# A change to a kernel

A Trainium2 kernel in Tile for eight cores. Each change is traced through the code before it is run; then its result is given, and at the end why.

## The inputs

From the reference program:

~~~python
kernel_name = 'mk_hybrid_d1_jaxref_r8_fc5d6f'
~~~

The reference program's inputs, by name, type and shape, before any split over the cores:

~~~text
L0_attn_a_x: bfloat16 [1, 2048, 128]
L0_attn_a_adaptive_scale: bfloat16 [16]
L0_attn_a_Wq: bfloat16 [1024, 128]
L0_attn_a_bq: bfloat16 [1024]
L0_attn_a_Wk: bfloat16 [1024, 128]
L0_attn_a_bk: bfloat16 [1024]
L0_attn_a_Wv: bfloat16 [1024, 128]
L0_attn_a_bv: bfloat16 [1024]
L0_attn_a_Wo: bfloat16 [128, 1024]
L0_attn_a_bo: bfloat16 [128]
L0_attn_a_gamma: bfloat16 [128]
L0_attn_a_beta: bfloat16 [128]
L0_attn_b_w_aq: bfloat16 [128, 8, 128]
L0_attn_b_w_ak: bfloat16 [128, 8, 128]
L0_attn_b_w_av: bfloat16 [128, 8, 128]
L0_attn_b_w_ao: bfloat16 [8, 128, 128]
L0_ffn_W1: bfloat16 [128, 512]
L0_ffn_b1: bfloat16 [512]
L0_ffn_W2: bfloat16 [512, 128]
L0_ffn_b2: bfloat16 [128]
~~~

## The kernel

This version passes the check below. Parts that the changes do not touch are left out, as marked.

~~~python
import math
import ml_dtypes
import numpy as np
import concourse.bass as bass
from concourse import masks, mybir
F32 = mybir.dt.float32
BF = mybir.dt.bfloat16
I32 = mybir.dt.int32
ACT = mybir.ActivationFunctionType
OP = mybir.AluOpType
AX = mybir.AxisListType
# ... lines 12 to 20 stand in the diff
NEG = -1e30
def input_shard_spec():
    eight = ("core_a", "core_b", "hbm")
    return {
        "L0_attn_a_Wq": (eight, None),
        "L0_attn_a_Wk": (eight, None),
        "L0_attn_a_Wv": (eight, None),
        "L0_attn_a_bq": (eight,),
        "L0_attn_a_adaptive_scale": (eight,),
        "L0_attn_b_w_aq": (None, eight, None),
        "L0_attn_b_w_ak": (None, eight, None),
        "L0_attn_b_w_av": (None, eight, None),
    }
class _Step:
# ... lines 35 to 41 stand in the diff
class _Planner:
    HOP = 0.18
    def __init__(self, res, cost):
        self.free = {}
        self.res = {k: [0.0] * n for k, n in res.items()}
        self.events = {}
        self.tasks = []
        self.cost = cost
        self.count = 0
        self.now = 0.0
    def add(self, gen, prio, ready=None):
        t = {"gen": gen, "prio": prio, "ready": self.now if ready is None else ready, "eng": None, "id": self.count, "bank": None}
        self.count += 1
        self._advance(t, None)
    def _advance(self, t, msg):
# ... lines 57 to 62 left out
        if t not in self.tasks:
            self.tasks.append(t)
    def _plan(self, t):
        st = t["step"]
        ready = t["ready"]
        for e in st.need:
            if e not in self.events:
                return None
            ready = max(ready, self.events[e] + self.HOP)
        banks = [()]
        for r in st.acq:
            banks = [b + (x,) for b in banks for x in r.split("|")]
        best = None
        for i, bank in enumerate(banks):
            at, ok = ready, True
            for r in set(bank):
                n, f = bank.count(r), sorted(self.res[r])
                if len(f) < n:
                    ok = False
                    break
                at = max(at, f[n - 1])
            if not ok:
# ... lines 85 to 91 stand in the diff
    def run(self):
        while self.tasks:
            plans = [(p, t) for p, t in ((self._plan(t), t) for t in self.tasks) if p is not None]
            assert plans, "no step can start"
            p0, t0 = min(plans, key=lambda x: (x[0][1], x[1]["prio"], x[1]["id"]))
            cand = [(p, t) for p, t in plans if p[2] == p0[2] and p[1] <= p0[1] + 0.12]
            (k, b, e, bank), t = min(cand, key=lambda x: (x[1]["prio"], x[1]["id"]))
            st = t["step"]
            for r in bank:
                f = sorted(self.res[r])
                f.pop(0)
# ... lines 103 to 109 stand in the diff
            for r in st.rel:
                self.res[t["bank"] if r == "bank" else r].append(end + self.HOP)
            for ev in st.fire:
                self.events[ev] = end
            self._advance(t, (e, bank))
def _rope_tables():
    half = 64
    f = np.power(10000.0, -np.arange(half, dtype=np.float64) / half)
# ... lines 118 to 127 left out
def _emit(tc, ins, outs):
    nc = tc.nc
    out = outs[0][:, :, :]
    g = lambda k: ins[k][tuple(slice(None) for _ in ins[k].shape)]
    x2 = g("L0_attn_a_x").rearrange("b n d -> (b n) d")
    out2 = out.rearrange("b n d -> (b n) d")
# ... lines 134 to 136 left out
    with (
        tc.sbuf_pool(name="cst", bufs=1) as cst,
        tc.sbuf_pool(name="big", bufs=1) as big,
        tc.sbuf_pool(name="wk", bufs=2) as wk,
        tc.sbuf_pool(name="pp", bufs=6) as pp,
        tc.psum_pool(name="ps", bufs=3) as ps,
    ):
        def s_ps():
            return ps.tile([128, 1024], F32, name="s_ps", tag="s", bufs=3)
        def m_ps(shape, dt):
            return ps.tile(shape, dt, name="m_ps", tag="m", bufs=1)
        def av_ps(shape):
# ... lines 149 to 159 stand in the diff
        sc2 = cst.tile([128, 2], BF, name="sc2")
        bq = cst.tile([128, 1], BF, name="bq")
        nc.scalar.dma_start(out=wkk[:], in_=g("L0_attn_a_Wk"))
        nc.scalar.dma_start(out=wq[:], in_=g("L0_attn_a_Wq"))
        nc.scalar.dma_start(out=sc2[:], in_=g("L0_attn_a_adaptive_scale").unsqueeze(0).to_broadcast([128, 2]))
        nc.scalar.dma_start(out=bq[:], in_=g("L0_attn_a_bq").unsqueeze(1))
        nc.scalar.dma_start(out=wv[:], in_=g("L0_attn_a_Wv"))
        ident = cst.tile([128, 128], BF, name="ident")
        masks.make_identity(nc, ident[:])
        half = cst.tile([128, 4], F32, name="half")
        nc.gpsimd.memset(half[:], -0.5)
        ones_r = cst.tile([1, 128], BF, name="ones_r")
        nc.gpsimd.memset(ones_r[:], 1.0)
        VA = big.tile([128, 16, 2, 65], BF, name="VA")
        nc.gpsimd.memset(VA[:, :, :, 64:65], 1.0)
        def load(name, shape, src, eng=nc.sync):
            t = cst.tile(shape, BF, name=name)
            eng.dma_start(out=t[:], in_=src)
            return t
        wo = load("wo", [128, 1024], g("L0_attn_a_Wo"))
        bo = load("bo", [1, 128], g("L0_attn_a_bo").unsqueeze(0))
        bv = cst.tile([128, 8], BF, name="bv")
        with nc.allow_non_contiguous_dma(reason="1024 biases onto partitions, once"):
# ... lines 183 to 199 stand in the diff
        wak = load("wak", [128, 128], g("L0_attn_b_w_ak").rearrange("m h d -> m (h d)"))
        wav = load("wav", [128, 128], g("L0_attn_b_w_av").rearrange("m h d -> m (h d)"))
        wao = load("wao", [128, 8, 128], g("L0_attn_b_w_ao").rearrange("h d m -> d h m"))
        cosT = load("cosT", [128, N], cos_d[:, :])
        sinT = load("sinT", [128, N], sin_d[:, :])
        xn = big.tile([128, 16, 128], BF, name="xn")
        xnT = big.tile([128, N], BF, name="xnT")
        QT = big.tile([128, N], BF, name="QT")
        KT = big.tile([128, N], BF, name="KT")
        QB = big.tile([128, N], BF, name="QB")
# ... lines 210 to 235 stand in the diff
        phase = {"a": True}
        def cost(e):
            if e == "act":
                return 1.2 if phase["a"] else 0.3
            return 0.0
        plan = _Planner({"s": 3, "m": 1, "av": 1, "p": 20, "pb": 6}, cost)
        EV = ("dve", "act")
        def bank_tile(bank, shape, dt):
            if bank == "m":
                return m_ps(shape, dt)
            w = shape[1] * (shape[2] if len(shape) > 2 else 1)
            t = s_ps()[:]
            if dt == BF:
                t = t.bitcast(BF)
            t = t[: shape[0], 0:w]
            return t if len(shape) == 2 else t.rearrange("p (a b) -> p a b", a=shape[1])
        def MS():
            return "m" if phase["a"] else "m|s"
        def copy(e, dst, src):
            (nc.scalar.copy if e == "act" else nc.vector.tensor_copy)(dst, src)
        def ev_dur(n):
            return 0.07 + 0.00105 * n
        def first_weights():
            for w, d, k in ((wkk, wkT, "wk"), (wq, wqT, "wq"), (wv, wvT, "wv")):
                yield _Step("pe", 0.12, acq="m")
                tp = m_ps([128, 128], BF)
                nc.tensor.transpose(tp[:], w[:], ident[:])
                yield _Step("act", 0.17, rel="m", fire=[k])
                nc.scalar.copy(d[:], tp[:])
        def scales():
            yield _Step("dve", 0.3, fire=["asc"])
            nc.vector.tensor_scalar(asc8[0:64, :], sc2[0:64, 0:1], 0.125, None, op0=OP.mult)
            nc.vector.tensor_scalar(asc8[64:128, :], sc2[64:128, 1:2], 0.125, None, op0=OP.mult)
            nc.vector.tensor_tensor(bqs[:], bq[:], asc8[:], op=OP.mult)
        def late_weights():
            for k in range(2):
                yield _Step("pe", 0.45, acq="m")
                tp = m_ps([128, 4, 128], BF)
                for i in range(4):
                    j = 4 * k + i
# ... lines 276 to 287 stand in the diff
                nc.gpsimd.tensor_scalar(d[:, 0:64], s[:, 64:128], -1.0, None, op0=OP.mult)
# ... lines 289 to 295 stand in the diff
            yield _Step("dve", 0.85)
            st = wk.tile([128, 4, 6], F32, name="st4", bufs=4)
            for t in range(4):
                nc.vector.bn_stats(st[:, t, :], xt[:, 4 * b + t, :])
            yield _Step("dve", 0.65)
            sm = wk.tile([128, 4], F32, name="sm4", bufs=4)
            df = wk.tile([128, 4], F32, name="df4", bufs=4)
            m2 = wk.tile([128, 4], F32, name="m24", bufs=4)
            nc.vector.tensor_tensor(df[:], st[:, :, 1], st[:, :, 4], op=OP.subtract)
            nc.vector.tensor_tensor(m2[:], st[:, :, 2], st[:, :, 5], op=OP.add)
            nc.vector.tensor_tensor(sm[:], st[:, :, 1], st[:, :, 4], op=OP.add)
            nc.vector.tensor_tensor(df[:], df[:], df[:], op=OP.mult)
            nc.vector.tensor_scalar(m2[:], m2[:], 1.0 / 128, EPS, op0=OP.mult, op1=OP.add)
            nc.vector.tensor_scalar(sm[:], sm[:], 0.5, None, op0=OP.mult)
            nc.vector.scalar_tensor_tensor(m2[:], df[:], 0.25, m2[:], op0=OP.mult, op1=OP.add)
            yield _Step("pool", 1.0)
            rs = wk.tile([128, 4], F32, name="rs4", bufs=4)
            nc.gpsimd.tensor_tensor(rs[:], m2[:], half[:], op=OP.pow)
            if b == 0:
                yield _Step("dve", 0.53)
                nb = wk.tile([128, 4], F32, name="nb4", bufs=1)
                nc.vector.scalar_tensor_tensor(nb[:, 2:4], sm[:, 2:4], -1.0, rs[:, 2:4], op0=OP.mult, op1=OP.mult)
                for t in range(2):
                    nc.vector.tensor_scalar(xn[:, t, :], xt[:, t, :], sm[:, t : t + 1], rs[:, t : t + 1], op0=OP.subtract, op1=OP.mult)
# ... lines 320 to 325 left out
            blk = slice(512 * b, 512 * b + 512)
            yield _Step("pe", 0.45, acq="m")
            tp = m_ps([128, 4, 128], BF)
            for t in range(4):
                nc.tensor.transpose(tp[:, t, :], xn[:, 4 * b + t, :], ident[:])
            e, _ = yield _Step("act", 0.5, rel="m", fire=[("x", b)])
            copy(e, xnT[:, blk], tp[:].rearrange("p t f -> p (t f)"))
            if b == 0:
                yield _Step("pe", 0.8, acq="s", need=["wk", "wq"])
                kq = s_ps()
                nc.tensor.matmul(kq[:, 512:1024], wqT[:], xnT[:, blk], start=True, stop=True)
                nc.tensor.matmul(kq[:, 0:512], wkT[:], xnT[:, blk], start=True, stop=True)
                yield _Step("dve", 0.6, rel="s", need=["asc"], fire=[("k", 0), ("q", 0)])
                nc.vector.tensor_scalar(QT[:, blk], kq[:, 512:1024], asc8[:], bqs[:], op0=OP.mult, op1=OP.add)
                nc.scalar.copy(KT[:, blk], kq[:, 0:512])
            else:
                _, bank = yield _Step("pe", 0.4, acq="s|m", need=["wk"])
                kq = bank_tile(bank[0], [128, 512], F32)
                nc.tensor.matmul(kq[:, 0:512], wkT[:], xnT[:, blk], start=True, stop=True)
                e, _ = yield _Step("act", 0.5, rel="bank", fire=[("k", b)])
                copy(e, KT[:, blk], kq[:, 0:512])
        def v_block(b):
            yield _Step("pe", 0.45, acq="m", need=["wv", ("x", b)])
            vp = m_ps([128, 4, 2, 64], F32)
            for t in range(4):
                nc.tensor.matmul(vp[:, t, :, :].rearrange("p h d -> p (h d)"), xnT[:, 512 * b + 128 * t : 512 * b + 128 * t + 128], wvT[:], start=True, stop=True)
            yield _Step("dve", 0.62, rel="m", fire=[("v", b)])
            nc.vector.tensor_copy(VA[:, 4 * b : 4 * b + 4, :, 0:64], vp[:])
        def late_q(b):
            yield _Step("pe", 0.4, acq="m", need=["wq", ("x", b)])
            qp = m_ps([128, 512], F32)
            nc.tensor.matmul(qp[:], wqT[:], xnT[:, 512 * b : 512 * b + 512], start=True, stop=True)
# ... lines 358 to 446 stand in the diff
                cc.wait_inc(cc.sems[0], inc, acquire=[dst])
        def gather(dst, src):
            with tc.collective(replica_groups=GROUPS, shared_outs=[dst], sems=1) as cc:
                inc = cc.remote_dma_broadcast_einops(dst, src, remote_sem=cc.sems[0], repeat="R p f -> S p R f")
                cc.wait_inc(cc.sems[0], inc, acquire=[dst])
        def exchange(dst, src, c):
            if c == LAST:
                gather(dst[:], src[:])
# ... lines 455 to 486 stand in the diff
                yield from to_T(zR[:, t0 : t0 + n], z, c)
            else:
# ... lines 489 to 630 stand in the diff
            plan.add(prep_a(b), 1 + b, 2.3 + 0.2 * b)
# ... lines 632 to 652 stand in the diff
~~~

## The check

Each version is built for the chip and then run in the instruction-level simulator with its race detector on. The run must end, and the outputs must be finite and agree with the reference within bounds. A version can fail by a data race, a semaphore race, a deadlock, NaN or inf, wrong values, a read of memory that it has not written, or a refusal by the build. The simulator fills memory that was never written with NaN and refuses most reads of bytes that still belong to an earlier tile. Tile gives a tile its slot at its first write; tiles of one tag take their slots in the order in which the code first writes them, while other ready work may be reordered; a deadlock over slots is found when the kernel is built.

## Change 1, to the kernel above

~~~diff
--- before.py
+++ after.py
@@ -12,9 +12,9 @@
 EPS = 1e-5
 N = 2048
 GROUPS = [list(range(8))]
-CHUNKS = [(0, 1024, 128, 1), (1024, 512, 64, 1), (1536, 256, 32, 1), (1792, 256, 128, 2)]
+CHUNKS = [(0, 1024, 128), (1024, 512, 64), (1536, 384, 48), (1920, 128, 128)]
 LAST = len(CHUNKS) - 1
-SUB = 256
+SUBS = [(2 * i, 2) for i in range(7)] + [(14, 1), (15, 1)]
 SHIFT = 70.0
 RL_LO = math.exp(-80.0)
 RL_HI = math.exp(70.0)
@@ -35,7 +35,7 @@
     __slots__ = ("engs", "dur", "acq", "rel", "need", "fire")
     def __init__(self, engs, dur, acq=(), rel=(), need=(), fire=()):
         self.engs = (engs,) if isinstance(engs, str) else tuple(engs)
-        self.dur = dur
+        self.dur = tuple(dur) if isinstance(dur, (tuple, list)) else (dur,) * len(self.engs)
         self.acq = (acq,) if isinstance(acq, str) else tuple(acq)
         self.rel = (rel,) if isinstance(rel, str) else tuple(rel)
         self.need, self.fire = tuple(need), tuple(fire)
@@ -85,7 +85,7 @@
                 continue
             for e in st.engs:
                 b = max(self.free.get(e, 0.0), at + (self.HOP if t["eng"] not in (None, e) else 0.0))
-                k = b + (self.cost(e) if len(st.engs) > 1 else 0.0) + 0.05 * i
+                k = b + (self.cost(e) + st.dur[st.engs.index(e)] if len(st.engs) > 1 else 0.0) + 0.05 * i
                 if best is None or k < best[0]:
                     best = (k, b, e, bank)
         return best
@@ -103,7 +103,7 @@
                 self.res[r] = f
             if bank:
                 t["bank"] = bank[0]
-            end = b + st.dur
+            end = b + st.dur[st.engs.index(e)]
             self.now = b
             self.free[e] = end
             t["ready"], t["eng"] = end, e
@@ -149,11 +149,13 @@
             return ps.tile(shape, F32, name="av_ps", tag="av", bufs=1)
         nc.scalar.preload_act_table(ACT.Exp)
         xt = big.tile([128, 16, 128], BF, name="xt")
-        for b in range(4):
+        for b in range(3):
             nc.sync.dma_start(
                 out=xt[:, 4 * b : 4 * b + 4, :].rearrange("p (k t) d -> p k t d", k=2),
                 in_=x2[512 * b : 512 * b + 512, :].rearrange("(k p t) d -> p k t d", k=2, t=2),
             )
+        nc.sync.dma_start(out=xt[:, 12:14, :], in_=x2[1536:1792, :].rearrange("(p t) d -> p t d", t=2))
+        nc.sync.dma_start(out=xt[:, 14:16, :], in_=x2[1792:2048, :].rearrange("(t p) d -> p t d", t=2))
         wq = cst.tile([128, 128], BF, name="wq")
         wkk = cst.tile([128, 128], BF, name="wkk")
         wv = cst.tile([128, 128], BF, name="wv")
@@ -183,17 +185,16 @@
             nc.sync.dma_start(out=bv[:], in_=g("L0_attn_a_bv").rearrange("(s p) -> p s", p=128))
         pid = nc.sync.partition_id()
         xo = []
-        for c, (t0, n, r, nt) in enumerate(CHUNKS):
-            t = cst.tile([128, nt, 128], BF, name=f"xo{c}")
-            if nt == 1:
-                nc.sync.dma_start(out=t[:r, 0, :], in_=x2[bass.ds(pid * r + t0, r), :])
-            else:
-                nc.sync.dma_start(out=t[:], in_=x2[t0 : t0 + n, :].rearrange("(j p) d -> p j d", p=128))
+        for c, (t0, n, r) in enumerate(CHUNKS):
+            t = cst.tile([128, 128], BF, name=f"xo{c}")
+            nc.sync.dma_start(out=t[:r, :], in_=x2[t0 : t0 + n, :] if c == LAST else x2[bass.ds(pid * r + t0, r), :])
             xo.append(t)
         gam = load("gam", [128, 128], g("L0_attn_a_gamma").unsqueeze(0).to_broadcast([128, 128]))
         bet = load("bet", [128, 128], g("L0_attn_a_beta").unsqueeze(0).to_broadcast([128, 128]))
         w1 = load("w1", [128, 512], g("L0_ffn_W1"))
-        b1 = load("b1", [1, 512], g("L0_ffn_b1").unsqueeze(0))
+        b1 = cst.tile([128, 4], BF, name="b1")
+        with nc.allow_non_contiguous_dma(reason="512 biases onto partitions, once"):
+            nc.sync.dma_start(out=b1[:], in_=g("L0_ffn_b1").rearrange("(i p) -> p i", p=128))
         w2 = load("w2", [128, 4, 128], g("L0_ffn_W2").rearrange("(i p) m -> p i m", p=128))
         b2 = load("b2", [1, 128], g("L0_ffn_b2").unsqueeze(0))
         waq = load("waq", [128, 128], g("L0_attn_b_w_aq").rearrange("m h d -> m (h d)"))
@@ -210,26 +211,28 @@
         KB = big.tile([128, N], BF, name="KB")
         VB = big.tile([128, 16, 129], BF, name="VB")
         zR = big.tile([128, N], BF, name="zR")
-        rlA = big.tile([128, 8, 4], F32, name="rlA")
-        rlB = big.tile([128, 8, 2], F32, name="rlB")
-        veA = big.tile([128, LAST + 2], F32, name="veA")
+        rlA = big.tile([128, 32], F32, name="rlA")
+        rlB = big.tile([128, 16], F32, name="rlB")
+        vrA = big.tile([128, LAST + 1, 2], F32, name="vrA")
         aT = [big.tile([128, c[1]], BF, name=f"aT{i}") for i, c in enumerate(CHUNKS)]
-        aR = [big.tile([128, 8, c[2] * c[3]], BF, name=f"aR{i}") for i, c in enumerate(CHUNKS)]
+        aR = [big.tile([128, 8, c[2]], BF, name=f"aR{i}") for i, c in enumerate(CHUNKS)]
         zT = [big.tile([128, c[2]], BF, name=f"zT{i}") for i, c in enumerate(CHUNKS[:LAST])]
         oT = [big.tile([128, c[1]], BF, name=f"oT{i}") for i, c in enumerate(CHUNKS)]
-        oR = [big.tile([128, 8, c[2] * c[3]], BF, name=f"oR{i}") for i, c in enumerate(CHUNKS)]
-        fS = [big.tile([128, c[3], 128], BF, name=f"fS{i}") for i, c in enumerate(CHUNKS)]
+        oR = [big.tile([128, 8, c[2]], BF, name=f"oR{i}") for i, c in enumerate(CHUNKS)]
+        fS = [big.tile([128, 128], BF, name=f"fS{i}") for i, c in enumerate(CHUNKS)]
         fR = [big.tile([128, 8, 128], BF, name=f"fR{i}") for i in range(LAST)]
-        xnO = [cst.tile([128, c[3], 128], F32, name=f"xnO{i}") for i, c in enumerate(CHUNKS)]
-        xbO = [cst.tile([128, c[3], 128], F32, name=f"xbO{i}") for i, c in enumerate(CHUNKS)]
-        x2O = [cst.tile([128, c[3], 128], F32, name=f"x2O{i}") for i, c in enumerate(CHUNKS)]
+        xnO = [cst.tile([128, 128], F32, name=f"xnO{i}") for i, c in enumerate(CHUNKS)]
+        xbO = [cst.tile([128, 128], F32, name=f"xbO{i}") for i, c in enumerate(CHUNKS)]
+        x2O = [cst.tile([128, 128], F32, name=f"x2O{i}") for i, c in enumerate(CHUNKS)]
+        rowB = cst.tile([128, 2, 128], F32, name="rowB")
+        b1n = cst.tile([128, 4], BF, name="b1n")
         wqT = cst.tile([128, 128], BF, name="wqT")
         wkT = cst.tile([128, 128], BF, name="wkT")
         wvT = cst.tile([128, 128], BF, name="wvT")
         asc8 = cst.tile([128, 1], F32, name="asc8")
         bqs = cst.tile([128, 1], F32, name="bqs")
         woT = cst.tile([128, 8, 128], BF, name="woT")
-        brow = cst.tile([1, 128], BF, name="brow")
+        brow = cst.tile([1, 2, 128], BF, name="brow")
         waqs = cst.tile([128, 128], BF, name="waqs")
         waks = cst.tile([128, 128], BF, name="waks")
         maskn = cst.tile([128, 128], BF, name="maskn")
@@ -276,12 +279,21 @@
                     nc.tensor.transpose(tp[:, i, :], wo[:, 128 * j : 128 * j + 128], ident[:])
                 yield _Step("dve", 0.6, rel="m")
                 nc.vector.tensor_copy(woT[:, 4 * k : 4 * k + 4, :], tp[:])
-            yield _Step("pe", 0.8, acq="m")
-            bp = m_ps([1, 128], F32)
+            yield _Step("pe", 0.9, acq="m")
+            bp = m_ps([1, 2, 128], F32)
             for i in range(8):
-                nc.tensor.matmul(bp[:], bv[:, i : i + 1], woT[:, i, :], start=(i == 0), stop=(i == 7))
-            yield _Step("dve", 0.2, rel="m", fire=["wo"])
-            nc.vector.tensor_tensor(brow[:], bp[:], bo[:], op=OP.add)
+                nc.tensor.matmul(bp[:, 0, :], bv[:, i : i + 1], woT[:, i, :], start=(i == 0), stop=(i == 7), skip_group_check=True)
+            for i in range(4):
+                nc.tensor.matmul(bp[:, 1, :], b1[:, i : i + 1], w2[:, i, :], start=(i == 0), stop=(i == 3), skip_group_check=True)
+            yield _Step("dve", 0.5, rel="m")
+            nc.vector.tensor_tensor(brow[:, 0, :], bp[:, 0, :], bo[:], op=OP.add)
+            nc.vector.tensor_tensor(brow[:, 1, :], bp[:, 1, :], b2[:], op=OP.add)
+            nc.vector.tensor_scalar(b1n[:], b1[:], -1.0, None, op0=OP.mult)
+            yield _Step("pe", 0.4, acq="m")
+            bb = m_ps([128, 256], F32)
+            nc.tensor.matmul(bb[:], ones_r[:], brow[:].rearrange("p a b -> p (a b)"), start=True, stop=True)
+            yield _Step("dve", 0.34, rel="m", fire=["wo"])
+            nc.vector.tensor_copy(rowB[:].rearrange("p a b -> p (a b)"), bb[:])
         def pool_weights():
             for d, s in ((waqs, waq), (waks, wak)):
                 yield _Step("pool", 0.4)
@@ -289,7 +301,7 @@
                 nc.gpsimd.tensor_copy(d[:, 64:128], s[:, 0:64])
             yield _Step("pool", 0.5, fire=["pw"])
             nc.gpsimd.memset(VB[:, :, 128:129], 1.0)
-            nc.gpsimd.memset(veA[:], 0.0)
+            nc.gpsimd.memset(vrA[:], 0.0)
             nc.gpsimd.memset(maskn[:], 0.0)
             nc.gpsimd.affine_select(out=maskn[:], in_=maskn[:], compare_op=OP.is_ge, fill=NEG, base=0, pattern=[[1, 128]], channel_multiplier=-1)
         def prep_a(b):
@@ -358,89 +370,74 @@
             yield _Step("dve", 0.65, rel="m", need=["asc"], fire=[("q", b)])
             nc.vector.tensor_scalar(QT[:, 512 * b : 512 * b + 512], qp[:], asc8[:], bqs[:], op0=OP.mult, op1=OP.add)
         def rows(name, c, dt=F32):
-            return wk.tile([128, CHUNKS[c][3], 128], dt, name=f"{name}_{c}", bufs=1)
+            return wk.tile([128, 128], dt, name=f"{name}_{c}", bufs=1)
         def small(name, c, w):
-            return wk.tile([128, CHUNKS[c][3], w], F32, name=f"{name}_{c}", bufs=1)
+            return wk.tile([128, w], F32, name=f"{name}_{c}", bufs=1)
         def stats(src, c, tag, keep=None):
-            t0, n, r, nt = CHUNKS[c]
+            r = CHUNKS[c][2]
+            yield _Step("dve", 0.45)
             st = small(f"st{tag}", c, 6)
-            mv = small(f"mv{tag}", c, 2)
-            for j in range(nt):
-                nc.vector.bn_stats(st[:r, j, :], src[:r, j, :])
-            for j in range(nt):
-                nc.vector.bn_aggr(mv[:r, j, :], st[:r, j, :])
-            ve = small(f"ve{tag}", c, 1)[:, :, 0] if keep is None else keep
-            nc.vector.tensor_scalar(ve[:r, :], mv[:r, :, 1], EPS, None, op0=OP.add)
-            return mv, ve
-        def rstd(mv, ve, c, tag):
-            t0, n, r, nt = CHUNKS[c]
-            rs = small(f"rs{tag}", c, 1)[:, :, 0]
-            nc.gpsimd.tensor_tensor(rs[:r, :], ve[:r, :], half[:r, 0:nt], op=OP.pow)
+            mv = small(f"mv{tag}", c, 2) if keep is None else keep
+            nc.vector.bn_stats(st[:r, :], src[:r, :])
+            nc.vector.bn_aggr(mv[:r, :], st[:r, :])
+            yield _Step("pool", 0.5)
+            rs = small(f"rs{tag}", c, 1)
+            nc.gpsimd.tensor_scalar(rs[:r, :], mv[:r, 1:2], EPS, -0.5, op0=OP.add, op1=OP.pow)
             return mv, rs
         def normalize(dst, src, ln, c):
-            t0, n, r, nt = CHUNKS[c]
+            r = CHUNKS[c][2]
             mv, rs = ln
-            for j in range(nt):
-                nc.vector.tensor_scalar(dst[:r, j, :], src[:r, j, :], mv[:r, j, 0:1], rs[:r, j : j + 1], op0=OP.subtract, op1=OP.mult)
-        def d_stats(c):
-            return 0.65 if CHUNKS[c][3] == 1 else 0.95
-        def d_row(c, k=0.25):
-            return k * CHUNKS[c][3]
+            nc.vector.tensor_scalar(dst[:r, :], src[:r, :], mv[:r, 0:1], rs[:r, :], op0=OP.subtract, op1=OP.mult)
         def to_T(dst, src, c):
-            t0, n, r, nt = CHUNKS[c]
-            _, bank = yield _Step("pe", 0.12 * nt, acq=MS())
-            tp = bank_tile(bank[0], [128, nt * r], BF)
-            for j in range(nt):
-                nc.tensor.transpose(tp[:, r * j : r * j + r], src[:r, j, :], ident[:r, :r])
-            e, _ = yield _Step(EV, ev_dur(r * nt), rel="bank")
-            copy(e, dst, tp[:, 0 : nt * r])
+            r = CHUNKS[c][2]
+            _, bank = yield _Step("pe", 0.12, acq=MS())
+            tp = bank_tile(bank[0], [128, r], BF)
+            nc.tensor.transpose(tp[:, 0:r], src[:r, :], ident[:r, :r])
+            e, _ = yield _Step(EV, ev_dur(r), rel="bank")
+            copy(e, dst, tp[:, 0:r])
         def ffn(dst, src, ln, c, tag):
-            t0, n, r, nt = CHUNKS[c]
-            w = r * nt
+            r = CHUNKS[c][2]
+            yield _Step("dve", 0.26)
             nx = rows(f"nx{tag}", c, BF)
-            yield _Step("dve", d_row(c, 0.23))
             normalize(nx, src, ln, c)
-            nxT = wk.tile([128, w], BF, name=f"nxT_{c}", bufs=1)
+            plan.add(add_bias(src, c, tag), 13, plan.now)
+            nxT = wk.tile([128, r], BF, name=f"nxT{tag}_{c}", bufs=1)
             yield from to_T(nxT[:], nx, c)
-            _, bank = yield _Step("pe", 0.8 * nt, acq=MS() if nt == 1 else "s")
-            hp = bank_tile(bank[0], [128, 4 * w], F32)
+            _, bank = yield _Step("pe", 0.4, acq=MS())
+            hp = bank_tile(bank[0], [128, 4, r], F32)
             for i in range(4):
-                o = hp[:, w * i : w * i + w]
-                for j in range(nt):
-                    nc.tensor.matmul(o[:, r * j : r * j + r], b1[:, 128 * i : 128 * i + 128], ones_r[:, :r], start=True, stop=False, skip_group_check=True)
-                    nc.tensor.matmul(o[:, r * j : r * j + r], w1[:, 128 * i : 128 * i + 128], nxT[:, r * j : r * j + r], start=False, stop=True, skip_group_check=True)
-            hT = wk.tile([128, 4, w], BF, name=f"hT_{c}", bufs=1)
-            yield _Step("dve", ev_dur(4 * w), rel="bank")
-            nc.vector.tensor_scalar(hT[:], hp[:, 0 : 4 * w].rearrange("p (i w) -> p i w", i=4), 0.0, None, op0=OP.max)
-            _, bank = yield _Step("pe", 0.45 * nt, acq=MS())
-            fp = bank_tile(bank[0], [128, nt, 128], F32)
-            for j in range(nt):
-                nc.tensor.matmul(fp[:r, j, :], ones_r[:, :r], b2[:], start=True, stop=False, skip_group_check=True)
-                for i in range(4):
-                    nc.tensor.matmul(fp[:r, j, :], hT[:, i, r * j : r * j + r], w2[:, i, :], start=False, stop=(i == 3), skip_group_check=True)
-            yield _Step("dve", ev_dur(128 * nt), rel="bank")
-            nc.vector.tensor_tensor(dst[:r, :, :], fp[:r, :, :], src[:r, :, :], op=OP.add)
+                nc.tensor.matmul(hp[:, i, :], w1[:, 128 * i : 128 * i + 128], nxT[:], start=True, stop=True, skip_group_check=True)
+            hT = wk.tile([128, 4, r], BF, name=f"hT{tag}_{c}", bufs=1)
+            yield _Step("dve", ev_dur(4 * r), rel="bank")
+            nc.vector.tensor_tensor(hT[:], hp[:, :, :], b1n[:].unsqueeze(2).to_broadcast([128, 4, r]), op=OP.max)
+            _, bank = yield _Step("pe", 0.4, acq=MS())
+            fp = bank_tile(bank[0], [128, 128], F32)
+            for i in range(4):
+                nc.tensor.matmul(fp[:r, :], hT[:, i, :], w2[:, i, :], start=(i == 0), stop=(i == 3), skip_group_check=True)
+            yield _Step("dve", ev_dur(128), rel="bank", need=[("xb", tag, c)])
+            nc.vector.tensor_tensor(dst[:r, :], fp[:r, :], xb_of[tag, c][:r, :], op=OP.add)
+        xb_of = {}
+        def add_bias(src, c, tag):
+            r = CHUNKS[c][2]
+            yield _Step(("pool", "dve"), (0.27, 0.2), fire=[("xb", tag, c)])
+            xb_of[tag, c] = rows(f"xb{tag}", c)
+            nc.gpsimd.tensor_tensor(xb_of[tag, c][:r, :], src[:r, :], rowB[:r, 1, :], op=OP.add)
         def own_rows(c):
-            t0, n, r, nt = CHUNKS[c]
-            yield _Step("dve", d_stats(c))
-            ln = stats(xo[c], c, "o")
-            yield _Step("pool", 0.45 * nt)
-            ln = rstd(*ln, c, "o")
-            yield _Step("dve", d_row(c))
+            t0, n, r = CHUNKS[c]
+            ln = yield from stats(xo[c], c, "o")
+            yield _Step("dve", 0.25)
             normalize(xnO[c], xo[c], ln, c)
-            yield _Step("pool", 0.3 * nt, fire=[("own", c)])
-            nc.gpsimd.tensor_tensor(xbO[c][:r, :, :], xo[c][:r, :, :], bet[:r, :].unsqueeze(1).to_broadcast([r, nt, 128]), op=OP.add)
-        def mix(dst, res, recv, w, bias, c):
-            t0, n, r, nt = CHUNKS[c]
-            _, bank = yield _Step("pe", 0.6 * nt, acq=MS(), need=["wo", ("own", c)])
-            p = bank_tile(bank[0], [128, nt, 128], F32)
-            for j in range(nt):
-                if bias is not None:
-                    nc.tensor.matmul(p[:r, j, :], ones_r[:, :r], bias[:], start=True, stop=False, skip_group_check=True)
-                for i in range(8):
-                    nc.tensor.matmul(p[:r, j, :], recv[:, i, r * j : r * j + r], w[:, i, :], start=(i == 0 and bias is None), stop=(i == 7), skip_group_check=True)
-            yield _Step("dve", ev_dur(128 * nt), rel="bank")
-            nc.vector.tensor_tensor(dst[:r, :, :], p[:r, :, :], res[:r, :, :], op=OP.add)
+            yield _Step("pool", 0.55, need=["wo"], fire=[("own", c)])
+            nc.gpsimd.tensor_tensor(xbO[c][:r, :], xo[c][:r, :], bet[:r, :], op=OP.add)
+            nc.gpsimd.tensor_tensor(xnO[c][:r, :], xnO[c][:r, :], rowB[:r, 0, :], op=OP.add)
+        def mix(dst, res, recv, w, c):
+            r = CHUNKS[c][2]
+            _, bank = yield _Step("pe", 0.6, acq=MS(), need=["wo", ("own", c)])
+            p = bank_tile(bank[0], [128, 128], F32)
+            for i in range(8):
+                nc.tensor.matmul(p[:r, :], recv[:, i, :], w[:, i, :], start=(i == 0), stop=(i == 7), skip_group_check=True)
+            yield _Step("dve", ev_dur(128), rel="bank")
+            nc.vector.tensor_tensor(dst[:r, :], p[:r, :], res[:r, :], op=OP.add)
         def a2a(dst, src):
             with tc.collective(replica_groups=GROUPS, shared_outs=[dst], sems=1) as cc:
                 inc = cc.remote_dma_broadcast_einops(dst, src, remote_sem=cc.sems[0], rearrange="R p S f -> S p R f")
@@ -455,32 +452,25 @@
             else:
                 a2a(dst[:], src[:].rearrange("p (s r) -> p s r", s=8))
         XCHG = 2.6
+        def subs_of(c):
+            t0, n, r = CHUNKS[c]
+            return [s for s, (q, k) in enumerate(SUBS) if t0 <= 128 * q < t0 + n]
         def chain_a(c):
-            t0, n, r, nt = CHUNKS[c]
-            yield _Step("pool", XCHG, need=[("oa", s) for s in range(t0 // SUB, (t0 + n) // SUB)])
+            t0, n, r = CHUNKS[c]
+            yield _Step("pool", XCHG, need=[("oa", s) for s in subs_of(c)])
             exchange(aR[c], aT[c], c)
             y = rows("y", c)
-            yield from mix(y, xnO[c], aR[c], woT, brow, c)
-            yield _Step("dve", d_stats(c))
-            ln = stats(y, c, "y", keep=veA[:, c : c + nt])
-            yield _Step("pool", 0.45 * nt)
-            ln = rstd(*ln, c, "y")
-            yield _Step("dve", d_row(c, 0.7))
+            yield from mix(y, xnO[c], aR[c], woT, c)
+            mv, rs = yield from stats(y, c, "y", keep=vrA[:, c, :])
+            yield _Step("dve", 0.5)
+            x1 = rows("x1", c)
             t = rows("t", c)
-            normalize(t, y, ln, c)
-            nc.vector.tensor_tensor(t[:r, :, :], t[:r, :, :], gam[:r, :].unsqueeze(1).to_broadcast([r, nt, 128]), op=OP.mult)
-            x1 = rows("x1", c)
-            nc.vector.tensor_tensor(x1[:r, :, :], t[:r, :, :], xbO[c][:r, :, :], op=OP.add)
-            yield _Step("dve", d_stats(c))
-            ln = stats(x1, c, "x1")
-            yield _Step("pool", 0.45 * nt)
-            ln = rstd(*ln, c, "x1")
+            nc.vector.scalar_tensor_tensor(t[:r, :], y[:r, :], mv[:r, 0:1], gam[:r, :], op0=OP.subtract, op1=OP.mult)
+            nc.vector.scalar_tensor_tensor(x1[:r, :], t[:r, :], rs[:r, :], xbO[c][:r, :], op0=OP.mult, op1=OP.add)
+            ln = yield from stats(x1, c, "x1")
             yield from ffn(x2O[c], x1, ln, c, "a")
-            yield _Step("dve", d_stats(c))
-            ln = stats(x2O[c], c, "x2")
-            yield _Step("pool", 0.45 * nt)
-            ln = rstd(*ln, c, "x2")
-            yield _Step("dve", d_row(c, 0.23))
+            ln = yield from stats(x2O[c], c, "x2")
+            yield _Step("dve", 0.26)
             z = rows("z", c, BF)
             normalize(z, x2O[c], ln, c)
             if c == LAST:
@@ -489,142 +479,150 @@
                 yield from to_T(zT[c][:], z, c)
                 yield _Step("pool", XCHG)
                 gather(zR[:, t0 : t0 + n].rearrange("p (s r) -> p s r", s=8), zT[c][:])
-            for s in range(t0 // SUB, (t0 + n) // SUB):
-                ready = max(plan.now, plan.free["pool"] if c != LAST else 0.0)
-                plan.add(prep_b(s, True), 20 + s, ready)
-                plan.add(prep_b(s, False), 20 + s, ready)
-                plan.add(prep_v(s), 20 + s, ready)
+            ready = plan.free["pool"] if c != LAST else plan.now + 0.3
+            for s in subs_of(c):
+                plan.add(prep_b(s, False), 14, ready)
+                plan.add(prep_b(s, True), 14, ready)
+                plan.add(prep_v(s), 14, ready)
         def prep_b(s, is_q):
-            blk = slice(SUB * s, SUB * s + SUB)
+            qt, k = SUBS[s]
+            w_ = 128 * k
+            blk = slice(128 * qt, 128 * qt + w_)
             dst, w, ws = (QB, waq, waqs) if is_q else (KB, wak, waks)
-            _, bank = yield _Step("pe", 0.45, acq=MS(), need=["pw"])
-            p = bank_tile(bank[0], [128, 2, SUB], F32)
+            _, bank = yield _Step("pe", 0.3, acq=MS(), need=["pw"])
+            p = bank_tile(bank[0], [128, 2, w_], F32)
             nc.tensor.matmul(p[:, 0, :], w[:], zR[:, blk], start=True, stop=True, skip_group_check=True)
             nc.tensor.matmul(p[:, 1, :], ws[:], zR[:, blk], start=True, stop=True, skip_group_check=True)
-            yield _Step("dve", 0.66, rel="bank")
-            t1 = wk.tile([128, SUB], BF, name="t1", bufs=4)
-            t2 = wk.tile([128, SUB], BF, name="t2", bufs=4)
+            yield _Step("dve", 2 * ev_dur(w_), rel="bank")
+            t1 = wk.tile([128, w_], BF, name=f"t1{k}", bufs=6)
+            t2 = wk.tile([128, w_], BF, name=f"t2{k}", bufs=6)
             nc.vector.tensor_tensor(t1[:], p[:, 0, :], cosT[:, blk], op=OP.mult)
             nc.vector.tensor_tensor(t2[:], p[:, 1, :], sinT[:, blk], op=OP.mult)
-            yield _Step("dve", 0.2, fire=[("bq" if is_q else "bk", s)])
-            nc.vector.tensor_tensor(dst[:, blk], t1[:], t2[:], op=OP.add)
+            e, _ = yield _Step(("dve", "pool"), (0.2, 0.002 * w_), fire=[("bq" if is_q else "bk", s)])
+            (nc.vector if e == "dve" else nc.gpsimd).tensor_tensor(dst[:, blk], t1[:], t2[:], op=OP.add)
         def prep_v(s):
+            qt, k = SUBS[s]
             _, bank = yield _Step("pe", 0.25, acq=MS(), need=["pw"])
-            vp = bank_tile(bank[0], [128, 2, 128], F32)
-            for t in range(2):
-                nc.tensor.matmul(vp[:, t, :], zR[:, SUB * s + 128 * t : SUB * s + 128 * t + 128], wav[:], start=True, stop=True, skip_group_check=True)
-            e, _ = yield _Step(EV, 0.34, rel="bank", fire=[("bv", s)])
-            copy(e, VB[:, 2 * s : 2 * s + 2, 0:128], vp[:, :, :])
+            vp = bank_tile(bank[0], [128, k, 128], F32)
+            for t in range(qt, qt + k):
+                nc.tensor.matmul(vp[:, t - qt, :], zR[:, 128 * t : 128 * t + 128], wav[:], start=True, stop=True, skip_group_check=True)
+            e, _ = yield _Step(EV, ev_dur(128 * k), rel="bank", fire=[("bv", s)])
+            copy(e, VB[:, qt : qt + k, 0:128], vp[:, :, :])
         def chain_b(c):
-            t0, n, r, nt = CHUNKS[c]
-            yield _Step("pool", XCHG, need=[("ob", s) for s in range(t0 // SUB, (t0 + n) // SUB)])
+            t0, n, r = CHUNKS[c]
+            yield _Step("pool", XCHG, need=[("ob", s) for s in subs_of(c)])
             exchange(oR[c], oT[c], c)
             x3 = rows("x3", c)
-            yield from mix(x3, x2O[c], oR[c], wao, None, c)
-            yield _Step("dve", d_stats(c))
-            ln = stats(x3, c, "x3")
-            yield _Step("pool", 0.45 * nt)
-            ln = rstd(*ln, c, "x3")
+            yield from mix(x3, x2O[c], oR[c], wao, c)
+            ln = yield from stats(x3, c, "x3")
             yield from ffn(fS[c], x3, ln, c, "b")
             if c == LAST:
                 yield _Step("sync", 0.1)
-                nc.sync.dma_start(out=out2[t0 : t0 + n, :].rearrange("(j p) d -> p j d", p=128), in_=fS[c][:])
+                nc.sync.dma_start(out=out2[t0 : t0 + n, :], in_=fS[c][:])
             else:
                 yield _Step("pool", XCHG)
-                gather(fR[c][:r, :, :], fS[c][:r, 0, :])
+                gather(fR[c][:r, :, :], fS[c][:r, :])
                 nc.sync.dma_start(out=out2[t0 : t0 + n, :].rearrange("(s r) d -> r s d", s=8), in_=fR[c][:r, :, :])
         def chunk_of(tok):
-            for c, (t0, n, r, nt) in enumerate(CHUNKS):
+            for c, (t0, n, r) in enumerate(CHUNKS):
                 if t0 <= tok < t0 + n:
-                    return c
+                    return c, tok - t0
         av_now = {}
-        def unit_a(i, s, grp, nA):
-            q0 = s * SUB
-            need = [("k", grp), ("q", s // 2)] + ([("sc", i - 1)] if i else [])
-            yield _Step("pe", 0.75, acq=("s", "s"), need=need, fire=[("sc", i)])
+        def unit_a(i, s, kts, first, last, nA):
+            qt, k = SUBS[s]
+            w = 128 * k
+            groups = sorted({kt // 4 for kt in kts})
+            need = [("k", b) for b in groups] + [("q", qt // 4)] + ([("sc", i - 1)] if i else [])
+            yield _Step("pe", 0.65, acq=("s", "s"), need=need, fire=[("sc", i)])
             if i == nA - 1:
                 phase["a"] = False
             S = [s_ps(), s_ps()]
-            for kl in range(4):
-                kt = 4 * grp + kl
+            for j, kt in enumerate(kts):
                 for h in range(2):
                     hs = slice(64 * h, 64 * h + 64)
-                    nc.tensor.matmul(S[h][:, kl * SUB : kl * SUB + SUB], KT[hs, 128 * kt : 128 * kt + 128], QT[hs, q0 : q0 + SUB], start=True, stop=True, skip_group_check=True)
+                    nc.tensor.matmul(S[h][:, j * w : j * w + w], KT[hs, 128 * kt : 128 * kt + 128], QT[hs, 128 * qt : 128 * qt + w], start=True, stop=True, skip_group_check=True)
             P = []
             for h in range(2):
                 yield _Step("act", 0.905, acq="p", rel="s")
-                P.append(pp.tile([128, 4, SUB], BF, name="pA", tag="p", bufs=20))
-                nc.scalar.activation(P[h][:].rearrange("p a b -> p (a b)"), S[h][:], ACT.Exp, bias=-SHIFT)
+                P.append(pp.tile([128, 1024], BF, name="pA", tag="p", bufs=20))
+                nc.scalar.activation(P[h][:], S[h][:], ACT.Exp, bias=-SHIFT)
             for h in range(2):
-                first = grp == 0 and h == 0
-                need = [("v", grp)] if h == 0 else []
-                if grp and not h:
-                    need.append(("av", s, grp - 1))
-                yield _Step("pe", 0.4, acq="av" if first else (), rel="p", need=need, fire=[("av", s, grp)] if h else ())
-                if first:
-                    av_now["a"] = av_ps([128, 4, 65])
+                start = first and h == 0
+                need = [("v", b) for b in groups] if h == 0 else []
+                if not first and not h:
+                    need.append(("av", s, kts[0] - 1))
+                yield _Step("pe", 0.3, acq="av" if start else (), rel="p", need=need, fire=[("av", s, kts[-1])] if h else ())
+                if start:
+                    av_now["a"] = av_ps([128, 2 * k, 65])
                 av = av_now["a"]
-                for kl in range(4):
-                    kt = 4 * grp + kl
-                    for j in range(2):
-                        nc.tensor.matmul(av[:, 2 * j + h, :], P[h][:, kl, 128 * j : 128 * j + 128], VA[:, kt, h, :],
-                                         start=(kt == 0 and h == 0 and j == 0), stop=(kt == 15), skip_group_check=True)
-            if grp < 3:
+                for j, kt in enumerate(kts):
+                    for q in range(k):
+                        nc.tensor.matmul(av[:, 2 * q + h, :], P[h][:, j * w + 128 * q : j * w + 128 * q + 128], VA[:, kt, h, :], start=start, stop=(kt == 15), skip_group_check=True)
+                        start = False
+            if not last:
                 return
             yield _Step("dve", 0.5, rel="av")
-            nc.vector.reciprocal(rlA[:, s, :], av[:, :, 64])
-            at = wk.tile([128, 4, 64], BF, name="at", bufs=4)
-            nc.vector.tensor_tensor(at[:], av[:, :, 0:64], rlA[:, s, :].unsqueeze(2).to_broadcast([128, 4, 64]), op=OP.mult)
-            yield _Step("pe", 0.22, acq="m")
-            tp = m_ps([128, 2, 128], BF)
-            for j in range(2):
-                nc.tensor.transpose(tp[:, j, :], at[:, 2 * j : 2 * j + 2, :].rearrange("p a d -> p (a d)"), ident[:])
-            c = chunk_of(s * SUB)
-            l0 = s * SUB - CHUNKS[c][0]
-            yield _Step("dve", 0.34, rel="m", fire=[("oa", s)])
-            nc.vector.tensor_copy(aT[c][:, l0 : l0 + SUB].rearrange("p (a t) -> p t a", t=2), tp[:])
-        def unit_b(i, s, cur, first, last, prev, nA):
-            q0 = s * SUB
+            rl = rlA[:, 2 * qt : 2 * qt + 2 * k]
+            nc.vector.reciprocal(rl, av[:, :, 64])
+            at = wk.tile([128, 2 * k, 64], BF, name=f"at{k}", bufs=3)
+            nc.vector.tensor_tensor(at[:], av[:, :, 0:64], rl.unsqueeze(2).to_broadcast([128, 2 * k, 64]), op=OP.mult)
+            _, bank = yield _Step("pe", 0.22, acq=MS())
+            tp = bank_tile(bank[0], [128, k, 128], BF)
+            for q in range(k):
+                nc.tensor.transpose(tp[:, q, :], at[:, 2 * q : 2 * q + 2, :].rearrange("p a d -> p (a d)"), ident[:])
+            c, l0 = chunk_of(128 * qt)
+            e, _ = yield _Step(EV, ev_dur(128 * k), rel="bank", fire=[("oa", s)])
+            copy(e, aT[c][:, l0 : l0 + w].rearrange("p (a t) -> p t a", t=k), tp[:, :, :])
+        def unit_b(i, s, cur, first, last, nA):
+            qt, k = SUBS[s]
             w = sum(n for _, _, n in cur)
-            need = [("bq", s), ("sc", nA - 1)] + [("bk", j) for j in range(s + 1)] + ([("sb", i - 1)] if i else [])
+            keys = [j for j in range(s + 1) if any(SUBS[j][0] <= kt < SUBS[j][0] + SUBS[j][1] for kt, _, _ in cur)]
+            need = [("bq", s), ("sc", nA - 1)] + [("bk", j) for j in keys] + ([("sb", i - 1)] if i else [])
             yield _Step("pe", 0.0006 * w, acq="s", need=need, fire=[("sb", i)])
             S = s_ps()
             w = 0
-            for kt, qo, n in cur:
+            for kt, q, n in cur:
                 o = S[:, w : w + n]
-                diag = kt >= 2 * s
-                nc.tensor.matmul(o, KB[:, 128 * kt : 128 * kt + 128], QB[:, q0 + qo : q0 + qo + n], start=True, stop=not diag, skip_group_check=True)
+                diag = kt == q
+                nc.tensor.matmul(o, KB[:, 128 * kt : 128 * kt + 128], QB[:, 128 * q : 128 * q + n], start=True, stop=not diag, skip_group_check=True)
                 if diag:
                     nc.tensor.matmul(o[:, 0:128], ident[:], maskn[:], start=False, stop=True, skip_group_check=True)
                 w += n
             yield _Step("act", 0.055 + 0.000833 * w, acq="pb", rel="s")
             P = pp.tile([128, 1024], BF, name="pB", tag="pb", bufs=6)
             nc.scalar.activation(P[:, 0:w], S[:, 0:w], ACT.Exp, scale=1.0 / 128)
-            need = [("bv", j) for j in range(s + 1)] + ([] if first else [("avb", prev)])
-            yield _Step("pe", 0.0007 * w, acq="av" if first else (), rel="pb", need=need, fire=[("avb", i)])
+            need = [("bv", j) for j in keys] + ([] if first else [("avb", i - 1)])
+            yield _Step("pe", 0.00055 * w, acq="av" if first else (), rel="pb", need=need, fire=[("avb", i)])
             if first:
-                av_now["b"] = av_ps([128, 2, 129])
+                av_now["b"] = av_ps([128, k, 129])
             av, w = av_now["b"], 0
-            for kt, qo, n in cur:
-                for j in range(n // 128):
-                    qt = qo // 128 + j
-                    nc.tensor.matmul(av[:, qt, :], P[:, w : w + 128], VB[:, kt, :], start=first, stop=(kt == 2 * s + qt), skip_group_check=True)
+            for kt, q, n in cur:
+                for j in range(q, q + n // 128):
+                    nc.tensor.matmul(av[:, j - qt, :], P[:, w : w + 128], VB[:, kt, :], start=first, stop=(kt == j), skip_group_check=True)
                     first = False
                     w += 128
             if not last:
                 return
             yield _Step("dve", 0.5, rel="av")
-            nc.vector.reciprocal(rlB[:, s, :], av[:, :, 128])
-            ot = wk.tile([128, 2, 128], BF, name="ot", bufs=4)
-            nc.vector.tensor_tensor(ot[:], av[:, :, 0:128], rlB[:, s, :].unsqueeze(2).to_broadcast([128, 2, 128]), op=OP.mult)
+            rl = rlB[:, qt : qt + k]
+            nc.vector.reciprocal(rl, av[:, :, 128])
+            ot = wk.tile([128, k, 128], BF, name=f"ot{k}", bufs=3)
+            nc.vector.tensor_tensor(ot[:], av[:, :, 0:128], rl.unsqueeze(2).to_broadcast([128, k, 128]), op=OP.mult)
             _, bank = yield _Step("pe", 0.22, acq=MS())
-            tp = bank_tile(bank[0], [128, 2, 128], BF)
-            for j in range(2):
+            tp = bank_tile(bank[0], [128, k, 128], BF)
+            for j in range(k):
                 nc.tensor.transpose(tp[:, j, :], ot[:, j, :], ident[:])
-            c = chunk_of(s * SUB)
-            l0 = s * SUB - CHUNKS[c][0]
-            e, _ = yield _Step(EV, 0.34, rel="bank", fire=[("ob", s)])
-            copy(e, oT[c][:, l0 : l0 + SUB], tp.rearrange("p a b -> p (a b)") if bank[0] == "s" else tp[:].rearrange("p a b -> p (a b)"))
+            c, l0 = chunk_of(128 * qt)
+            e, _ = yield _Step(EV, ev_dur(128 * k), rel="bank", fire=[("ob", s)])
+            copy(e, oT[c][:, l0 : l0 + 128 * k].rearrange("p (a b) -> p a b", a=k), tp[:, :, :])
+        def a_units(s):
+            g_ = 8 // SUBS[s][1]
+            return [(s, list(range(j, j + g_))) for j in range(0, 16, g_)]
+        def b_units(s):
+            qt, k = SUBS[s]
+            lst = [(kt, max(qt, kt), 128 * (qt + k - max(qt, kt))) for kt in range(qt + k)]
+            g_ = 8 // k
+            return [lst[j : j + g_] for j in range(0, len(lst), g_)]
         plan.add(first_weights(), 0, 3.0)
         plan.add(scales(), 0, 4.5)
         for b in range(4):
@@ -632,21 +630,21 @@
             plan.add(v_block(b), 3 + b, 0.0)
             if b:
                 plan.add(late_q(b), 8 + b, 8.0)
-        order = [(s, grp) for grp in range(4) for s in range(2)] + [(s, grp) for s in range(2, 8) for grp in range(4)]
+        au = [a_units(s) for s in range(len(SUBS))]
+        order = [u for pair in zip(au[0], au[1]) for u in pair] + [u for us in au[2:] for u in us]
         nA = len(order)
-        for i, (s, grp) in enumerate(order):
-            plan.add(unit_a(i, s, grp, nA), 6)
-        plan.add(late_weights(), 40, 12.0)
+        for i, (s, kts) in enumerate(order):
+            plan.add(unit_a(i, s, kts, kts[0] == 0, kts[-1] == 15, nA), 6)
+        plan.add(late_weights(), 9, 14.0)
         plan.add(pool_weights(), 40, 12.0)
         for c in range(LAST + 1):
             plan.add(own_rows(c), 41 + c, 14.0)
-            plan.add(chain_a(c), 2 if c == LAST else 12 + c)
-            plan.add(chain_b(c), 1 if c == LAST else 30 + c)
+            plan.add(chain_a(c), 2 if c == LAST else 12, 0.0)
+            plan.add(chain_b(c), 1 if c == LAST else 16, 0.0)
         i = 0
-        for s in range(8):
-            lst = [(kt, 0, 256) for kt in range(2 * s)] + [(2 * s, 0, 256), (2 * s + 1, 128, 128)]
-            groups = [lst[j : j + 4] for j in range(0, len(lst), 4)]
-            for j, cur in enumerate(groups):
-                plan.add(unit_b(i, s, cur, j == 0, j == len(groups) - 1, i - 1, nA), 7)
+        for s in range(len(SUBS)):
+            us = b_units(s)
+            for j, cur in enumerate(us):
+                plan.add(unit_b(i, s, cur, j == 0, j == len(us) - 1, nA), 7)
                 i += 1
         plan.run()
~~~

### Trace

1. The diff in order.
 - `CHUNKS` loses a field and becomes 1024/512/384/128 tokens with r = 128/64/48/128. `SUBS` replaces `SUB`: seven pairs of tiles, then tiles 14 and 15 alone.
 - `_Step.dur` becomes a tuple per engine, and the planner adds it to its engine choice.
 - `xt` tiles 12-13 and 14-15 get separate loads. `xo` becomes 2-D, and `b1` becomes [128,4].
 - `rlA`, `rlB`, `vrA`, `aR`, `oR`, `fS`, `xnO`, `xbO`, `x2O` change shape. `rowB` and `b1n` are new, and `brow` becomes [1,2,128].
 - `late_weights` folds the biases. `stats`, `normalize`, `to_T`, `ffn`, `own_rows` and `mix` lose j, and `add_bias` is new.
 - `chain_a`, `prep_b`, `prep_v`, `chain_b`, `unit_a` and `unit_b` follow `SUBS`. Priorities and ready times change.

2. Token order. For tiles 0-13 a pair holds token 256k+2p+t. Tiles 14 and 15 are loaded with `"(t p) d -> p t d"`, so tile 14 holds 1792+p. Is the order undone correctly? `unit_a` writes `aT[...].rearrange("p (a t) -> p t a", t=k)`. For k=2 column 2a+t comes from tile t, row a; for k=1 it is the identity. Both give natural order, which `cosT` and the causal mask need.

3. Chunk bounds. `subs_of(0)` gives 0-3, `subs_of(1)` gives 4-5. `subs_of(2)` covers 1536 to 1920, so starts 1536 and 1792 give 6 and 7. `subs_of(3)` gives 8 (start 1920). For sub 7, `chunk_of(1792)` gives (2, 256), and columns 256:384 fill `aT2` exactly. The 384/8 = 48 columns match `aR2` [128,8,48], `xo[2][:48]` and `zT2`. Rows 48 and up are never read, because every operand is cut with `:r`.

4. Attention A. Pairs take four key tiles of 256 columns, and single tiles take eight of 128; both fill 1024 columns and no matmul crosses a 512-column bank. Sub 0 fires `("av",0,3)`, and the next unit needs `kts[0]-1` = 3. Sub 8 has units 0-7 and 8-15: it fires 7, then needs 7. Its `groups` are [0,1] and [2,3], so `k` and `v` events cover all keys.

 Does `start` clear a partial sum? It is true only for the first matmul of the first unit with h=0, then set False. The Trainium skill's PSUM page says a clear covers the bank's bits and later matmuls overwrite where a bit is clear. The other `2*q+h` columns therefore begin by overwriting and then add.

5. Shared `av`. Subs 0 and 1 interleave their scores. Sub 1's first AV step must acquire `av`, which sub 0 releases at its closing DVE step. Sub 1 meanwhile holds at most 8 of 20 `p` slots, so sub 0's remaining units still get theirs. No cycle.

6. Attention B. For sub 1, qt=2: entries (0,2,256), (1,2,256), (2,2,256), (3,3,128), total 896 columns, and the pieces start at 0, 256, 512, 768. `diag = kt == q` marks kt 2 and 3 only. The mask matmul directly follows its own start, before another start clears the bank. For sub 8, two units of eight 128-column pieces; only kt=15 is diagonal.

 Is the narrower `need` too narrow? `keys` lists every sub whose tiles occur in `cur`, and `bk` and `bv` use it; `bq` covers the queries. `("avb", i - 1)` orders later units of a sub. Sub s can hold `av` only after its scores, and its `acq="av"` waits until the previous holder has released it.

7. Bias folding. relu(h+b1) = max(h,-b1)+b1, so the remainder is b1·W2+b2. `b1[p,i]` is element 128i+p, matching `w1[:, 128*i...]` and `w2[:, i, :]`. `bp[:, 1, :]` opens with a start in the bank holding the finished `bp[:, 0, :]`; only bits are cleared, so row 0's data survives. `brow` is broadcast through `ones_r` into a 256-column `bb`, then `rowB`. Row 0 goes into `xnO` once, and `mix` no longer adds it; row 1 goes into `xb`. `chain_b`'s mix gets `x2O` without a bias, as the removed `None` meant.

8. Order of the new data. `rowB` is written in the step firing `wo`; `own_rows` needs `wo`, and `mix` needs `("own", c)`, so `add_bias` comes later still. Could `xb_of[tag, c]` be looked up before it exists? The final add needs `("xb", tag, c)`; `run` sets that event and at once advances `add_bias`, which fills the entry before another step is chosen. The planner may cost it on `dve` while the code uses gpsimd; that affects the time estimate, not the dependency that the framework tracks.

9. `vrA` is [128,4,2], indexed by c 0-3. Its memset is on pool, ready at 12.0, while `chain_a(0)` needs four finished A subs, 16 units of two 0.905 exps, roughly 29 later. A memset falling after the statistics is not supported by these figures.

10. Operand legality. GpSimd's new operations touch only SBUF, among it `mv`, `rs`, `xnO`, `rowB`, `t1`, `t2`. `hT`'s max takes one PSUM input (`hp`) and one SBUF broadcast. `hp` at r=128 is 512 fp32, one bank. `scalar_tensor_tensor` takes SBUF operands all from partition 0. `add` then `pow` as immediates on GpSimd: the Trainium skill does not say, though nothing printed forbids it.

11. Slots. Chunk 0 creates eight `prep_b` on `t12`/`t22` with six buffers. Each add is ready directly after its mults, and may go to DVE or pool by estimated finish, so tiles free steadily. The `wk` names carrying tag and c are written once each. `at` and `ot` with three buffers are consumed by the next transpose, and single `av` keeps their producers serial. SBUF growth is a few KiB, with `aR`, `oR` and LAST rows shrinking.

12. Weighing. No step leads to a failure. The riskiest new access is the read of `xb_of[tag, c]` and its tile, closed by `need=[("xb", tag, c)]`; next is single-tile `aT` order, closed by `t=k`. Residual doubt is the GpSimd immediate form and 48-row exchanges. The forecast is a pass.

Verdict before the run: it passes the check (chance of passing: 85 in 100).

### Result

The version was refused by the build.

~~~text
AssertionError: tensor_scalar on nc.gpsimd: op0=add and op1=pow must each be one of bypass, add, subtract, mult, max, min, is_equal, is_gt, is_ge, is_le, is_lt, the Pool engine's TENSOR_SCALAR op set (neuron-cc: NCC_IXCG966 "Instruction engine check failed (Pool)"; a bit-vector op pair is a Vector-engine-only form there, NCC_IBIR766). not_equal and the bit-vector ops run on nc.vector.tensor_scalar; divide, pow, mod and abs_max on neither engine's tensor_scalar
~~~

## Trying a fix

The build refuses a `tensor_scalar` on `nc.gpsimd` with op0=add and op1=pow, and adds that pow is allowed on neither engine's `tensor_scalar`. The only printed line with that pair is in `stats`, where change 1 fused adding EPS to the variance and raising it to -0.5. `own_rows`, `chain_a` and `chain_b` all reach it through `yield from stats`. Before the change, a Vector `tensor_scalar` added EPS and `rstd` used a GpSimd `tensor_tensor` pow with `half`, a form still present in `prep_a`. The repair must supply both operations without a pow in a `tensor_scalar`. Splitting them inside the same Pool step keeps the merged `stats`, the `mv` layout and `vrA`. The other printed GpSimd `tensor_scalar` uses only mult, so it stays.

~~~diff
--- before.py
+++ after.py
@@ -383,5 +383,6 @@
             yield _Step("pool", 0.5)
             rs = small(f"rs{tag}", c, 1)
-            nc.gpsimd.tensor_scalar(rs[:r, :], mv[:r, 1:2], EPS, -0.5, op0=OP.add, op1=OP.pow)
+            nc.gpsimd.tensor_scalar(rs[:r, :], mv[:r, 1:2], EPS, None, op0=OP.add)
+            nc.gpsimd.tensor_tensor(rs[:r, :], rs[:r, :], half[:r, 0:1], op=OP.pow)
             return mv, rs
         def normalize(dst, src, ln, c):
~~~

Add is in the allowed set, and a `tensor_tensor` pow with `half` already builds in `prep_a`. `half` holds -0.5 in fp32 on all 128 partitions, so `half[:r, 0:1]` matches `rs` for r of 128, 64 and 48. The in-place pow reads the same partitions that the add wrote, and the framework tracks that dependency. No tile or space is added. The remaining risk is a second fault hidden by the refusal, in the new chunks, slots or schedule. Chance of passing: 80 in 100.

The patched version passed the check.

The run confirms the split into a Pool `tensor_scalar` add and a `tensor_tensor` pow, together with the rest of change 1. The patched version was not run on a chip. The patch cures the fault, since both operations are still computed, now in accepted forms. It gives up only the single fused instruction. The EPS add could equally sit on the Vector engine after `bn_aggr`, where it stood before.

## Why change 1 failed

The rule that decides the case comes from the message: an op is accepted per instruction, so `pow` in a Pool `tensor_tensor` says nothing about `pow` in a `tensor_scalar`. Before the change, `rstd` kept to the accepted form, with the exponent read from `half`.

On a chip. The build refuses this version, so no program exists and nothing reaches a chip.

The trace in hindsight. Step 10 reached the line and closed it wrongly, on the absence of a rule: "nothing printed forbids it". Step 12 still listed "the GpSimd immediate form" as a residual doubt, but its sentence "No step leads to a failure" is false, and it ranked the read of `xb_of[tag, c]`, which is sound, as the riskiest access. The printed code gave a warning: `rstd` and the untouched `prep_a` both raise to -0.5 through `tensor_tensor` against `half`, a tile filled with a constant, although a scalar immediate would be simpler. That hints at the limit; the op list itself is printed only in the message.

Step 8's remark that `add_bias` may be costed on `dve` while gpsimd runs it is right and harmless here. Step 5's "at most 8 of 20" is right: sub 1 has four units with two `p` tiles each. Step 11 gave no byte sum; the run of the patched version showed no fault of space or slots.

To carry over. When a change puts an op into a `tensor_scalar`, by fusing two instructions or otherwise, check each op against the op set of that instruction on its engine. `pow` passing in a Pool `tensor_tensor` does not make it legal in a `tensor_scalar`, on Pool or on the Vector engine.
